# Four-layer graph network pass with gathered messages and one-hot scatter

A Trainium2 kernel in raw Bass, and a series of changes to it. Each change is traced through the code, then its result is given.

For layers 0 to 2, node features are turned into lookup tables by TensorE, copied out of PSUM by ScalarE and VectorE, and stored to DRAM by SP; for layer 3, SP stores the features themselves. For each layer, GpSimd walks the edges in turns of five groups of five 128-edge tiles: it copies a group's indices from `gather_index` into `index_slots` and issues indirect DMAs that fill `rows`. VectorE forms the messages (ScalarE adds a Silu in layer 0), splits them into three BF16 parts and builds one-hot operands, and TensorE sums them into four PSUM banks with matmuls. After each layer, a node update and a normalisation produce the next features. The engines are ordered against each other by named semaphores, whose thresholds in the edge loops are computed from `turn` and `g`; most of the constants at the start come from GpSimd iotas in `big`, counted on `iotas`.

## The inputs

The reference program's inputs, by name, type and shape:

~~~text
x: float32 [12500, 16]
src: int32 [400000]
dst: int32 [400000]
edge_attr_2: float32 [400000, 2]
edge_attr_8: float32 [400000, 8]
edge_type_8: int32 [400000]
edge_weight: float32 [400000]
node_vec1: float32 [12500, 1]
L0_gnn_W_msg_tp: float32 [16, 8, 16]
L0_gnn_W_msg_lin: float32 [16, 16]
L0_gnn_W_upd_tp: float32 [16, 16, 16]
L0_gnn_W_upd_lin: float32 [16, 16]
L1_gnn_edge_emb: float32 [8, 256]
L1_gnn_w_ih: float32 [48, 16]
L1_gnn_w_hh: float32 [48, 16]
L1_gnn_b_ih: float32 [48]
L1_gnn_b_hh: float32 [48]
L2_gnn_W: float32 [16, 16, 16]
~~~

## The kernel

This version passes the check below.

~~~python
import math
from contextlib import ExitStack
import concourse.bass as bass
from concourse import mybir
F32 = mybir.dt.float32
BF16 = mybir.dt.bfloat16
FP16 = mybir.dt.float16
I32 = mybir.dt.int32
ALU = mybir.AluOpType
ACT = mybir.ActivationFunctionType
AX = mybir.AxisListType
P = 128
GROUP = 5
GROUPS = 5
TURN = GROUP * GROUPS
LO = 8
D = 16
BANK = 512
SPLITS = 3
STAT_SLOT = [0, 1, 0, 1, 2]
def gnn_kernel(nc, x, src, dst, attr2, attr8, etype, weight, w_msg_tp, w_msg_lin, w_upd_tp,
               w_upd_lin, emb, w_ih, w_hh, b_ih, b_hh, w_hat, out):
    N = x.shape[0]
    TILES = src.shape[1]
    TURNS = TILES // TURN
    assert TURNS * TURN == TILES
    HI = -(-N // LO)
    COLS = -(-HI // 4)
    CHUNKS = -(-HI // P)
    HIP = CHUNKS * P
    FULL, PART, TAIL = N // LO // P, N // LO % P, N % LO
    J = attr8.shape[2]
    NB = 4
    CELLS = (NB - 1) * (NB - 1)
    NORM_MSG = 1.0 / math.sqrt(D * J)
    NORM_UPD = 1.0 / math.sqrt(D * D)
    NORM_LIN = 1.0 / math.sqrt(D)
    OUTPUT_SCALING = 1.0 / 128.0
    EPS = 1e-5
    B_, K_, C_, D_, E_, H_ = 0.1, 5.0, 1.0, 5.0, 0.9, 0.1
    table0 = nc.dram_tensor("table0", [HIP * LO, J * D], F32).ap()
    table1 = nc.dram_tensor("table1", [HIP * LO * J, D], F32).ap()
    table2 = nc.dram_tensor("table2", [HIP * LO * CELLS, 4 * D], F32).ap()
    table3 = nc.dram_tensor("table3", [HIP * LO, D], F32).ap()
    TABLES = [table0, table1, table2]
    ROW = [J * D, D, 4 * D, D]
    WIDTH = [LO * J * D, LO * J * D, LO * CELLS * 4 * D]
    with ExitStack() as ctx:
        def sb(name, shape, dt=F32):
            return ctx.enter_context(nc.sbuf_tensor(name, shape, dt))
        sems = {}
        def sem(name):
            if name not in sems:
                sems[name] = ctx.enter_context(nc.semaphore(name))
            return sems[name]
        big = sb("big", [P, TILES * J if TILES * J > 25000 else 25000])
        gather_index = sb("gather_index", [P, 2, TILES], I32)
        hi_of_edge = sb("hi_of_edge", [P, TILES])
        lo_of_edge = sb("lo_of_edge", [P, TILES], BF16)
        iota_hi = sb("iota_hi", [P, 4 * COLS], FP16)
        iota_lo = sb("iota_lo", [P, LO], BF16)
        onehot_hi = sb("onehot_hi", [P, GROUP, 4 * COLS], BF16)
        onehot_lo = sb("onehot_lo", [P, GROUP, LO], BF16)
        stationary = sb("stationary", [P, 3, SPLITS, GROUP, LO, D], BF16)
        rows = sb("rows", [P, TURN, P])
        index_slots = sb("index_slots", [P, 2, TURN], I32)
        product = sb("product", [P, GROUP * P])
        msg_pre = sb("msg_pre", [P, GROUP, D])
        msg = sb("msg", [P, GROUP, D])
        rest = sb("rest", [P, GROUP, D])
        parts = sb("parts", [P, SPLITS, GROUP, D], BF16)
        xT = sb("xT", [P, HIP])
        ident = sb("ident", [P, P])
        mask_lo = sb("mask_lo", [P, LO])
        mask_f = sb("mask_f", [P, D])
        zeros = sb("zeros", [P, COLS], BF16)
        small = sb("small", [P, 4, CHUNKS * LO])
        waiter = sb("waiter", [P, 2], F32)
        eps = sb("eps", [P, 1])
        bias = sb("bias", [P, 2, 3])
        bias_sum = sb("bias_sum", [P, 3])
        ps = ctx.enter_context(nc.psum_tensor("ps", [P, 8, BANK], F32))
        acc = ps[:, 0:4, 0:COLS]
        BD_W = 2 * 2048 + P * 8
        block_diag = big[:, 0:BD_W]
        staging = big[:, BD_W:BD_W + 2 * WIDTH[2]].rearrange("p (s w) -> p s w", s=2)
        at = BD_W + 2 * WIDTH[2]
        def node_buffer():
            nonlocal at
            at += HIP
            return big[:, at - HIP:at]
        aggS, aggT, bufA, bufB = (node_buffer() for _ in range(4))
        xN = node_buffer()
        w_rep = big[:, at:at + 640]
        assert at + 640 <= 25000
        ends_i = big[:, at - 4 * HIP:at - 4 * HIP + TILES].bitcast(I32)
        edge_attr8 = big[:, 0:TILES * J].rearrange("p (t j) -> p t j", j=J)
        hat_w = big[:, 0:4 * TILES].rearrange("p (t k) -> p t k", k=4)
        cell = big[:, 0:2 * TILES].rearrange("p (t k) -> p t k", k=2)
        edge_attr2 = big[:, 4 * TILES:6 * TILES].rearrange("p (t k) -> p t k", k=2)
        hat_t1 = big[:, 6 * TILES:7 * TILES]
        hat_t2 = big[:, 7 * TILES:8 * TILES]
        hat_i = big[:, 7 * TILES:8 * TILES].bitcast(I32)
        edge_weight = big[:, 0:TILES]
        def columns(a, c):
            return a[:, c * COLS:(c + 1) * COLS]
        def pieces(layer):
            return WIDTH[layer] // BANK
        block = ctx.enter_context(nc.Block())
        @block.sync
        def _(sp):
            def node_rows(dram, sbuf, store, s):
                ends = [(dram[0:FULL * P * LO, :].rearrange("(c p l) f -> p c (l f)", p=P, l=LO),
                         sbuf[:, 0:FULL * P].rearrange("p (c w) -> p c w", w=P))]
                done = FULL * P * LO
                if PART:
                    ends.append((dram[done:done + PART * LO, :].rearrange("(p l) f -> p (l f)", l=LO),
                                 sbuf[0:PART, FULL * P:(FULL + 1) * P]))
                if TAIL:
                    done += PART * LO
                    ends.append((dram[done:done + TAIL, :].rearrange("(p l) f -> p (l f)", l=TAIL),
                                 sbuf[PART:PART + 1, FULL * P:FULL * P + TAIL * D]))
                for d, s_ in ends:
                    sp.dma_start(d if store else s_, s_ if store else d).then_inc(sem(s), 16)
                return 16 * len(ends)
            def weights(name, dram, to):
                for l in range(LO):
                    sp.dma_start(to[l * D:(l + 1) * D], dram).then_inc(sem(name), 16)
            def store_table(layer):
                t = TABLES[layer].rearrange("(c p l) f -> c p (l f)", c=CHUNKS, p=P)
                for c in range(CHUNKS):
                    sp.wait_ge(sem(f"table{layer}_filled"), pieces(layer) * (c + 1))
                    sp.dma_start(t[c], staging[:, c % 2, 0:WIDTH[layer]]).then_inc(
                        sem(f"table{layer}_stored{c % 2}"), 16)
            def table_stored(layer):
                for s in range(2):
                    sp.wait_ge(sem(f"table{layer}_stored{s}"), 16 * ((CHUNKS + 1 - s) // 2))
            sp.wait_ge(sem("x_cleared"), 1)
            node_rows(x, xN, False, "x_loaded")
            sp.dma_start(ends_i, src).then_inc(sem("ends0_loaded"), 16)
            sp.dma_start(gather_index[:, 0], dst).then_inc(sem("index0_loaded"), 16)
            weights("w_table0_loaded", w_msg_tp, w_rep[:, 0:J * D])
            store_table(0)
            table_stored(0)
            sp.wait_ge(sem("ends0_ready"), 2)
            sp.dma_start(edge_attr8, attr8).then_inc(sem("attr8_loaded"), 16)
            sp.wait_ge(sem("agg0_copied"), 1)
            weights("w_node0_loaded", w_upd_tp, block_diag[:, 4096:4096 + D * D])
            weights("w_node0_loaded", w_msg_lin, w_rep[:, 0:D])
            weights("w_node0_loaded", w_upd_lin, w_rep[:, D:2 * D])
            sp.wait_ge(sem("x1_ready"), 1)
            weights("w_table1_loaded", emb, w_rep[:, 0:J * D])
            sp.dma_start(ends_i, etype).then_inc(sem("index1_loaded"), 16)
            sp.dma_start(gather_index[:, 0], src).then_inc(sem("index1_loaded"), 16)
            sp.wait_ge(sem("index1_ready"), 1)
            sp.dma_start(ends_i, dst).then_inc(sem("ends1_loaded"), 16)
            store_table(1)
            table_stored(1)
            sp.wait_ge(sem("agg1_copied"), 1)
            weights("w_node1_loaded", w_ih, w_rep[:, 0:3 * D])
            weights("w_node1_loaded", w_hh, w_rep[:, 3 * D:6 * D])
            for l in range(LO):
                sp.dma_start(bias[l * D:(l + 1) * D, 0, :], b_ih).then_inc(sem("w_node1_loaded"), 16)
                sp.dma_start(bias[l * D:(l + 1) * D, 1, :], b_hh).then_inc(sem("w_node1_loaded"), 16)
            sp.wait_ge(sem("x2_ready"), 1)
            weights("w_table2_loaded", w_hat, w_rep[:, 0:NB * NB * D])
            sp.dma_start(ends_i, src).then_inc(sem("ends2_loaded"), 16)
            store_table(2)
            table_stored(2)
            sp.wait_ge(sem("ends2_ready"), 2)
            sp.dma_start(edge_attr2, attr2).then_inc(sem("attr2_loaded"), 16)
            sp.dma_start(gather_index[:, 0], dst).then_inc(sem("attr2_loaded"), 16)
            sp.dma_start(hat_i, src).then_inc(sem("attr2_loaded"), 16)
            sp.wait_ge(sem("x3_ready"), 1)
            sp.dma_start(table3.rearrange("(c p l) f -> p c (l f)", p=P, l=LO),
                         xN.rearrange("p (c w) -> p c w", w=P)).then_inc(sem("table3_stored"), 16)
            sp.dma_start(gather_index[:, 0], src).then_inc(sem("index3_loaded"), 16)
            sp.dma_start(gather_index[:, 1], dst).then_inc(sem("index3_loaded"), 16)
            sp.dma_start(edge_weight, weight).then_inc(sem("weight_loaded"), 16)
            sp.wait_ge(sem("x4_ready"), 1)
            n = node_rows(out, xN, True, "out_stored")
            sp.wait_ge(sem("out_stored"), n)
        @block.gpsimd
        def _(pool):
            pool.iota(big[:, 0:P].bitcast(I32), [[1, P]], base=0, channel_multiplier=-1).then_inc(sem("iotas"), 1)
            pool.iota(big[:, P:P + LO].bitcast(I32), [[-D, LO]], base=0, channel_multiplier=1).then_inc(sem("iotas"), 1)
            pool.iota(big[:, 2 * P:2 * P + D].bitcast(I32), [[-1, D]], base=0, channel_multiplier=1).then_inc(sem("iotas"), 1)
            pool.iota(big[:, 3 * P:3 * P + 4 * COLS].bitcast(I32), [[1, 4 * COLS]], base=0, channel_multiplier=0).then_inc(sem("iotas"), 1)
            pool.memset(waiter[:], 0).then_inc(sem("iotas"), 1)
            def gathers(layer, table, ends):
                w = ROW[layer]
                used, copied = sem(f"rows_used{layer}"), sem(f"index_copied{layer}")
                with pool.Fori(0, TURNS) as turn:
                    for g in range(GROUPS):
                        pool.wait_ge(used, turn * GROUPS + g + 1)
                        for e in range(ends):
                            pool.tensor_copy(index_slots[:, e, g * GROUP:(g + 1) * GROUP],
                                             gather_index[:, e, bass.ds(turn * TURN + g * GROUP, GROUP)]
                                             ).then_inc(copied, 1)
                        pool.wait_ge(copied, turn * (GROUPS * (ends + 1)) + g * (ends + 1) + ends)
                        pool.tensor_tensor(waiter[:, 1:2], waiter[:, 0:1], waiter[:, 0:1], ALU.add).then_inc(copied, 1)
                        for e in range(ends):
                            for k in range(g * GROUP, (g + 1) * GROUP):
                                pool.indirect_dma_start(
                                    out=rows[:, k, e * w:(e + 1) * w], out_offset=None, in_=table,
                                    in_offset=bass.IndirectOffsetOnAxis(ap=index_slots[:, e, k:k + 1], axis=0),
                                ).then_inc(sem(f"rows_gathered{layer}_{g}"), 16)
            pool.wait_ge(sem("iotas"), 5)
            for layer in range(4):
                if layer < 3:
                    for s in range(2):
                        pool.wait_ge(sem(f"table{layer}_stored{s}"), 16 * ((CHUNKS + 1 - s) // 2))
                if layer == 0:
                    pool.wait_ge(sem("index0_loaded"), 16)
                if layer == 1:
                    pool.wait_ge(sem("index1_ready"), 1)
                if layer == 2:
                    pool.wait_ge(sem("hat_index_ready"), 1)
                if layer == 3:
                    pool.wait_ge(sem("table3_stored"), 16)
                    pool.wait_ge(sem("index3_loaded"), 32)
                gathers(layer, (TABLES + [table3])[layer], 2 if layer == 3 else 1)
        @block.tensor
        def _(pe):
            def to_feature_major(name, array, ready):
                pe.wait_ge(sem(ready), 1)
                for c in range(CHUNKS):
                    mm = pe.transpose(ps[:, 4 + c // 4, (c % 4) * P:(c % 4 + 1) * P],
                                      array[:, c * P:(c + 1) * P], ident[:])
                mm.then_inc(sem(name), 1)
            def table(layer):
                pe.wait_ge(sem(f"w_table{layer}_ready"), 1)
                pe.wait_ge(sem(f"xT{layer}_ready"), 1)
                n = pieces(layer)
                for k in range(CHUNKS * n):
                    c, q = divmod(k, n)
                    if k >= 4:
                        pe.wait_ge(sem(f"table{layer}_filled"), k - 3)
                    pe.matmul(ps[:, 4 + k % 4, :], lhsT=xT[:, c * P:(c + 1) * P],
                              rhs=block_diag[:, q * BANK:(q + 1) * BANK], start=True, stop=True
                              ).then_inc(sem(f"table{layer}_products"), 1)
            def scatter(layer):
                if layer:
                    pe.wait_ge(sem(f"xT{layer}_ready"), 1)
                used = sem(f"tiles_used{layer}")
                for b in range(4):
                    mm = pe.matmul(ps[:, b, 0:COLS], lhsT=zeros[:, 0:P], rhs=zeros[:], start=True, stop=False)
                mm.then_inc(used, TURN)
                with pe.Fori(0, TURNS) as turn:
                    for g in range(GROUPS):
                        pe.wait_ge(sem(f"stationary_ready{layer}"), turn * (SPLITS * GROUPS) + SPLITS * (g + 1))
                        for t in range(GROUP):
                            pe.wait_ge(sem(f"onehot_ready{layer}"), turn * TURN + g * GROUP + t + 1)
                            for s in range(SPLITS):
                                lhsT = stationary[:, STAT_SLOT[g], s, t].rearrange("p l f -> p (l f)")
                                for b in range(4):
                                    mm = pe.matmul(ps[:, b, 0:COLS], lhsT=lhsT, rhs=columns(onehot_hi[:, t], b),
                                                   start=False, stop=False, skip_group_check=True)
                            mm.then_inc(used, 1)
                for b in range(4):
                    pe.matmul(ps[:, b, 0:COLS], lhsT=zeros[:, 0:P], rhs=zeros[:], start=False, stop=True
                              ).then_inc(sem(f"scatter{layer}_done"), 1)
            def node_products(name, lhsT, rhs, after, count=1):
                for c in range(4):
                    pe.wait_ge(sem(after), count if count > 0 else c + 1)
                    pe.matmul(ps[:, 4 + c, 0:COLS], lhsT=lhsT, rhs=columns(rhs, c), start=True, stop=True
                              ).then_inc(sem(name), 1)
            pe.wait_ge(sem("constants"), 8)
            to_feature_major("x0_transposed", xN, "x_whole")
            table(0)
            scatter(0)
            pe.wait_ge(sem("w_node0_ready"), 1)
            node_products("lin0", block_diag[:, 4096:4096 + P], aggS, "agg0_copied")
            steps = [(c, i) for c in range(4) for i in range(D)]
            pe.wait_ge(sem("lin0_copied"), 4)
            for k in range(len(steps) + 2):
                if k < len(steps):
                    c, i = steps[k]
                    if k >= 4:
                        pe.wait_ge(sem("upd_multiplied"), k - 3)
                    pe.matmul(ps[:, 4 + k % 4, 0:COLS], lhsT=block_diag[:, 2048 + i * P:2048 + (i + 1) * P],
                              rhs=columns(xT, c), start=True, stop=True).then_inc(sem("upd_spread"), 1)
                if k >= 2:
                    c, i = steps[k - 2]
                    pe.wait_ge(sem("upd_multiplied"), k - 1)
                    mm = pe.matmul(ps[:, c, 0:COLS], lhsT=block_diag[:, i * P:(i + 1) * P],
                                   rhs=columns(bufA, (k - 2) % 4), start=(i == 0), stop=(i == D - 1))
                    mm.then_inc(sem("upd_summed"), 1)
            node_products("lin1", block_diag[:, 4096 + P:4096 + 2 * P], aggS, "upd_silu", 4)
            pe.wait_ge(sem("lin1_copied"), 4)
            to_node_major = to_feature_major
            to_node_major("y0_transposed", bufB, "y0_ready")
            to_feature_major("x1_transposed", xN, "x1_ready")
            table(1)
            scatter(1)
            pe.wait_ge(sem("w_node1_ready"), 1)
            pe.wait_ge(sem("agg1_copied"), 1)
            wi = [block_diag[:, k * P:(k + 1) * P] for k in range(3)]
            wh = [block_diag[:, (3 + k) * P:(4 + k) * P] for k in range(3)]
            for gate in range(2):
                for c in range(4):
                    if gate:
                        pe.wait_ge(sem("gates_read"), c + 1)
                    pe.matmul(ps[:, 4 + c, 0:COLS], lhsT=wi[gate], rhs=columns(aggS, c), start=True, stop=False)
                    pe.matmul(ps[:, 4 + c, 0:COLS], lhsT=wh[gate], rhs=columns(xT, c), start=False, stop=True
                              ).then_inc(sem("gates"), 1)
            for c in range(4):
                pe.matmul(ps[:, c, 0:COLS], lhsT=wh[2], rhs=columns(xT, c), start=True, stop=True
                          ).then_inc(sem("gates"), 1)
            for c in range(4):
                pe.wait_ge(sem("gates_read"), 4 + c + 1)
                pe.matmul(ps[:, 4 + c, 0:COLS], lhsT=wi[2], rhs=columns(aggS, c), start=True, stop=True
                          ).then_inc(sem("gates"), 1)
            to_node_major("y1_transposed", bufB, "y1_ready")
            to_feature_major("x2_transposed", xN, "x2_ready")
            table(2)
            scatter(2)
            to_node_major("y2_transposed", bufB, "y2_ready")
            to_feature_major("x3_transposed", xN, "x3_ready")
            scatter(3)
            to_node_major("y3_transposed", bufB, "y3_ready")
        @block.scalar
        def _(act):
            def table(layer):
                n = pieces(layer)
                for k in range(0, CHUNKS * n, 2):
                    c, q = divmod(k, n)
                    if c >= 2:
                        act.wait_ge(sem(f"table{layer}_stored{c % 2}"), 16 * (c // 2))
                    act.wait_ge(sem(f"table{layer}_products"), k + 1)
                    if k:
                        act.wait_ge(sem(f"table{layer}_filled"), k)
                    act.activation(staging[:, c % 2, q * BANK:(q + 1) * BANK], ps[:, 4 + k % 4, :], ACT.Copy,
                                   scale=NORM_MSG if layer == 0 else 1.0).then_inc(sem(f"table{layer}_filled"), 1)
            def std(layer):
                act.wait_ge(sem(f"var{layer}"), 1)
                act.activation(small[:, 2, :], small[:, 1, :], ACT.Sqrt, bias=eps[:, 0:1], scale=1.0 / D
                               ).then_inc(sem(f"std{layer}"), 1)
            act.wait_ge(sem("constants"), 8)
            table(0)
            with act.Fori(0, TURNS) as turn:
                for g in range(GROUPS):
                    act.wait_ge(sem("pre_ready"), turn * GROUPS + g + 1)
                    act.activation(msg[:], msg_pre[:], ACT.Silu).then_inc(sem("silu_ready"), 1)
            for c in range(4):
                act.wait_ge(sem("lin0"), c + 1)
                act.activation(columns(aggT, c), ps[:, 4 + c, 0:COLS], ACT.Copy, scale=NORM_LIN
                               ).then_inc(sem("lin0_copied"), 1)
            for c in range(4):
                act.wait_ge(sem("upd_summed"), D * (c + 1))
                act.activation(columns(aggS, c), ps[:, c, 0:COLS], ACT.Silu, scale=NORM_UPD
                               ).then_inc(sem("upd_silu"), 1)
            std(0)
            table(1)
            act.wait_ge(sem("bias_summed"), 1)
            for gate, to in ((0, aggT), (1, bufA)):
                for c in range(4):
                    act.wait_ge(sem("gates"), 4 * gate + c + 1)
                    act.activation(columns(to, c), ps[:, 4 + c, 0:COLS], ACT.Sigmoid, bias=bias_sum[:, gate:gate + 1]
                                   ).then_inc(sem("gates_read"), 1)
            for c in range(4):
                act.wait_ge(sem("n_summed"), c + 1)
                act.activation(columns(bufB, c), columns(bufB, c), ACT.Tanh, bias=bias[:, 0, 2:3]
                               ).then_inc(sem("n_ready"), 1)
            std(1)
            table(2)
            std(2)
            std(3)
        @block.vector
        def _(dve):
            own = [0]
            def step(ins):
                own[0] += 1
                ins.then_inc(sem("dve_step"), 1)
                dve.wait_ge(sem("dve_step"), own[0])
            def to_feature_major(layer):
                dve.wait_ge(sem(f"x{layer}_transposed"), 1)
                for b in range(-(-CHUNKS // 4)):
                    w = min(BANK, HIP - b * BANK)
                    step(dve.tensor_copy(xT[:, b * BANK:b * BANK + w], ps[:, 4 + b, 0:w]))
                dve.nop().then_inc(sem(f"xT{layer}_ready"), 1)
            def layernorm(layer):
                dve.wait_ge(sem(f"y{layer}_transposed"), 1)
                y = aggT.rearrange("p (n f) -> p n f", f=D)
                sq = bufA.rearrange("p (n f) -> p n f", f=D)
                n = CHUNKS * LO
                for b in range(-(-CHUNKS // 4)):
                    w = min(BANK, HIP - b * BANK)
                    step(dve.tensor_copy(aggT[:, b * BANK:b * BANK + w], ps[:, 4 + b, 0:w]))
                step(dve.tensor_reduce(small[:, 0, :], y, AX.X, ALU.add))
                step(dve.tensor_scalar(small[:, 0, :], small[:, 0, :], 1.0 / D, None, ALU.mult))
                step(dve.tensor_tensor(y, y, small[:, 0, :].unsqueeze(2).to_broadcast([P, n, D]), ALU.subtract))
                step(dve.tensor_tensor(sq, y, y, ALU.mult))
                dve.tensor_reduce(small[:, 1, :], sq, AX.X, ALU.add).then_inc(sem(f"var{layer}"), 1)
                dve.wait_ge(sem(f"std{layer}"), 1)
                step(dve.reciprocal(small[:, 3, :], small[:, 2, :]))
                dve.tensor_tensor(xN.rearrange("p (n f) -> p n f", f=D), y,
                                  small[:, 3, :].unsqueeze(2).to_broadcast([P, n, D]), ALU.mult
                                  ).then_inc(sem(f"x{layer + 1}_ready"), 1)
            def blocks(to, weight, width):
                return dve.tensor_tensor(to.rearrange("p (l k) -> p l k", l=LO),
                                         weight.unsqueeze(1).to_broadcast([P, LO, width]),
                                         mask_lo[:].unsqueeze(2).to_broadcast([P, LO, width]), ALU.mult)
            def edge_ends(layer, loaded, t):
                dve.wait_ge(sem(loaded), 16)
                step(dve.tensor_scalar(hi_of_edge[:].bitcast(I32), t, 3, None, ALU.arith_shift_right))
                step(dve.tensor_scalar(t, t, LO - 1, None, ALU.bitwise_and))
                dve.tensor_copy(hi_of_edge[:], hi_of_edge[:].bitcast(I32)).then_inc(sem(f"ends{layer}_ready"), 1)
                dve.tensor_copy(lo_of_edge[:], t).then_inc(sem(f"ends{layer}_ready"), 1)
                dve.wait_ge(sem(f"ends{layer}_ready"), 2)
            def table(layer):
                n = pieces(layer)
                for k in range(1, CHUNKS * n, 2):
                    c, q = divmod(k, n)
                    if c >= 2:
                        dve.wait_ge(sem(f"table{layer}_stored{c % 2}"), 16 * (c // 2))
                    dve.wait_ge(sem(f"table{layer}_products"), k + 1)
                    dve.wait_ge(sem(f"table{layer}_filled"), k)
                    dve.tensor_scalar(staging[:, c % 2, q * BANK:(q + 1) * BANK], ps[:, 4 + k % 4, :],
                                      NORM_MSG if layer == 0 else 1.0, None, ALU.mult
                                      ).then_inc(sem(f"table{layer}_filled"), 1)
            def edges(layer):
                used, parted = sem(f"rows_used{layer}"), sem(f"parted{layer}")
                split, stat = sem(f"split{layer}"), sem(f"stationary_ready{layer}")
                tiles_used, chain = sem(f"tiles_used{layer}"), sem(f"message_step{layer}")
                dve.memset(rest[:], 0.0).then_inc(used, GROUPS)
                CHAIN = {0: 0, 1: 0, 2: 1, 3: 4}[layer]
                with dve.Fori(0, TURNS) as turn:
                    for g in range(GROUPS):
                        group = turn * GROUPS + g
                        tiles = bass.ds(turn * TURN + g * GROUP, GROUP)
                        ring = slice(g * GROUP, (g + 1) * GROUP)
                        dve.wait_ge(sem(f"rows_gathered{layer}_{g}"),
                                    (turn + 1) * (16 * GROUP * (2 if layer == 3 else 1)))
                        if layer == 0:
                            z = product[:].rearrange("p (t j f) -> p t j f", t=GROUP, j=J)
                            dve.tensor_tensor(z, rows[:, ring, :].rearrange("p t (j f) -> p t j f", j=J),
                                              edge_attr8[:, tiles, :].unsqueeze(3).to_broadcast([P, GROUP, J, D]),
                                              ALU.mult).then_inc(used, 1)
                            dve.wait_ge(used, group + GROUPS + 1)
                            dve.tensor_reduce(msg_pre[:], z.rearrange("p t j f -> p t f j"), AX.X, ALU.add
                                              ).then_inc(sem("pre_ready"), 1)
                            m = msg[:]
                            dve.wait_ge(sem("silu_ready"), group + 1)
                        if layer == 1:
                            m = rows[:, ring, 0:D]
                        if layer == 2:
                            z = product[:, 0:GROUP * 4 * D].rearrange("p (t k f) -> p t k f", t=GROUP, k=4)
                            dve.tensor_tensor(z, rows[:, ring, 0:4 * D].rearrange("p t (k f) -> p t k f", k=4),
                                              hat_w[:, tiles, :].unsqueeze(3).to_broadcast([P, GROUP, 4, D]),
                                              ALU.mult).then_inc(used, 1)
                            dve.wait_ge(used, group + GROUPS + 1)
                            dve.tensor_reduce(msg[:], z.rearrange("p t k f -> p t f k"), AX.X, ALU.add
                                              ).then_inc(chain, 1)
                            dve.wait_ge(chain, group + 1)
                            m = msg[:]
                        if layer == 3:
                            xi, xj = rows[:, ring, 0:D], rows[:, ring, D:2 * D]
                            den = product[:, 0:GROUP * D].rearrange("p (t f) -> p t f", t=GROUP)
                            num = product[:, GROUP * D:2 * GROUP * D].rearrange("p (t f) -> p t f", t=GROUP)
                            dve.tensor_scalar(den, xi, E_, D_, ALU.mult, ALU.add).then_inc(chain, 1)
                            dve.tensor_tensor(num, xi, xj, ALU.mult).then_inc(chain, 1)
                            dve.wait_ge(chain, turn * (CHAIN * GROUPS) + CHAIN * g + 2)
                            dve.scalar_tensor_tensor(out=den, in0=xj, scalar=H_, in1=den, op0=ALU.mult, op1=ALU.add
                                                     ).then_inc(used, 1)
                            dve.tensor_tensor(num, num, edge_weight[:, tiles].unsqueeze(2).to_broadcast([P, GROUP, D]),
                                              ALU.mult).then_inc(chain, 1)
                            dve.wait_ge(used, group + GROUPS + 1)
                            dve.reciprocal(msg_pre[:], den).then_inc(chain, 1)
                            dve.wait_ge(chain, turn * (CHAIN * GROUPS) + CHAIN * g + 4)
                            dve.tensor_tensor(msg[:], num, msg_pre[:], ALU.mult).then_inc(parted, 1)
                            dve.wait_ge(parted, group + 1)
                            m = msg[:]
                        dve.tensor_copy(parts[:, 0], m).then_inc(split, 1)
                        dve.tensor_tensor(onehot_lo[:], lo_of_edge[:, tiles].unsqueeze(2).to_broadcast([P, GROUP, LO]),
                                          iota_lo[:].unsqueeze(1).to_broadcast([P, GROUP, LO]), ALU.is_equal
                                          ).then_inc(split, 1)
                        dve.wait_ge(split, turn * (5 * GROUPS) + 5 * g + 2)
                        dve.tensor_tensor(rest[:], m, parts[:, 0], ALU.subtract).then_inc(split, 1)
                        ins = dve.tensor_tensor(parts[:, 1], m, parts[:, 0], ALU.subtract)
                        ins.then_inc(split, 1)
                        dve.wait_ge(split, turn * (5 * GROUPS) + 5 * g + 4)
                        dve.tensor_tensor(parts[:, 2], rest[:], parts[:, 1], ALU.subtract).then_inc(split, 1)
                        if layer == 1:
                            dve.nop().then_inc(used, 1)
                        dve.wait_ge(tiles_used, turn * TURN + TURN + GROUP * (g - 1))
                        dve.wait_ge(split, turn * (5 * GROUPS) + 5 * g + 5)
                        for s in range(SPLITS):
                            dve.tensor_tensor(stationary[:, STAT_SLOT[g], s],
                                              onehot_lo[:].unsqueeze(3).to_broadcast([P, GROUP, LO, D]),
                                              parts[:, s].unsqueeze(2).to_broadcast([P, GROUP, LO, D]),
                                              ALU.mult).then_inc(stat, 1)
                        for t in range(GROUP):
                            dve.wait_ge(tiles_used, turn * TURN + TURN + GROUP * (g - 1) + t + 1)
                            dve.tensor_scalar(onehot_hi[:, t], iota_hi[:],
                                              hi_of_edge[:, bass.ds(turn * TURN + g * GROUP + t, 1)], None,
                                              ALU.is_equal).then_inc(sem(f"onehot_ready{layer}"), 1)
                        dve.wait_ge(stat, group * SPLITS + SPLITS)
            c = sem("constants")
            dve.memset(zeros[:], 0.0).then_inc(c, 1)
            dve.memset(eps[:], EPS).then_inc(c, 1)
            dve.memset(xN, 0.0).then_inc(sem("x_cleared"), 1)
            dve.wait_ge(sem("iotas"), 5)
            dve.tensor_scalar(ident[:], big[:, 0:P].bitcast(I32), 0, None, ALU.is_equal).then_inc(c, 1)
            v = big[:, P:P + LO].bitcast(I32)
            step(dve.tensor_scalar(v, v, 4, None, ALU.arith_shift_right))
            dve.tensor_scalar(mask_lo[:], v, 0, None, ALU.is_equal).then_inc(c, 1)
            v = big[:, 2 * P:2 * P + D].bitcast(I32)
            step(dve.tensor_scalar(v, v, D - 1, None, ALU.bitwise_and))
            dve.tensor_scalar(mask_f[:], v, 0, None, ALU.is_equal).then_inc(c, 1)
            v = big[:, 3 * P:3 * P + 4 * COLS].bitcast(I32)
            dve.tensor_copy(iota_hi[:], v).then_inc(c, 1)
            dve.tensor_copy(iota_lo[:], v[:, 0:LO]).then_inc(c, 1)
            dve.tensor_copy(small[:, 0, 0:1], v[:, 0:1]).then_inc(c, 1)
            dve.wait_ge(c, 8)
            whole = 16 * (1 + (PART > 0) + (TAIL > 0))
            dve.wait_ge(sem("x_loaded"), whole)
            dve.nop().then_inc(sem("x_whole"), 1)
            edge_ends(0, "ends0_loaded", ends_i)
            dve.wait_ge(sem("w_table0_loaded"), 16 * LO)
            blocks(block_diag[:, 0:WIDTH[0]], w_rep[:, 0:J * D], J * D).then_inc(sem("w_table0_ready"), 1)
            to_feature_major(0)
            table(0)
            dve.wait_ge(sem("attr8_loaded"), 16)
            edges(0)
            dve.wait_ge(sem("scatter0_done"), 4)
            aggS4 = aggS[:, 0:4 * COLS].rearrange("p (b c) -> p b c", b=4)
            dve.tensor_copy(aggS4, acc).then_inc(sem("agg0_copied"), 1)
            dve.wait_ge(sem("w_node0_loaded"), 16 * 3 * LO)
            wu = block_diag[:, 4096:4096 + D * D].rearrange("p (i k) -> p i k", i=D)
            for i in range(D):
                step(blocks(block_diag[:, i * P:(i + 1) * P], wu[:, i], D))
                step(dve.tensor_scalar(block_diag[:, 2048 + i * P:2048 + (i + 1) * P]
                                       .rearrange("p (l k) -> p l k", l=LO),
                                       mask_lo[:].unsqueeze(2).to_broadcast([P, LO, D]), mask_f[:, i:i + 1], None,
                                       ALU.mult))
            step(blocks(block_diag[:, 4096:4096 + P], w_rep[:, 0:D], D))
            blocks(block_diag[:, 4096 + P:4096 + 2 * P], w_rep[:, D:2 * D], D).then_inc(sem("w_node0_ready"), 1)
            for k in range(4 * D):
                dve.wait_ge(sem("upd_spread"), k + 1)
                if k == 0:
                    dve.wait_ge(sem("lin0_copied"), 4)
                if k >= 4:
                    dve.wait_ge(sem("upd_summed"), k - 3)
                dve.tensor_tensor(columns(bufA, k % 4), ps[:, 4 + k % 4, 0:COLS], columns(aggT, k // D), ALU.mult
                                  ).then_inc(sem("upd_multiplied"), 1)
            step(dve.memset(bufB[:, 4 * COLS:HIP], 0.0))
            for c in range(4):
                dve.wait_ge(sem("lin1"), c + 1)
                step(dve.tensor_scalar(columns(bufB, c), ps[:, 4 + c, 0:COLS], NORM_LIN, None, ALU.mult))
                step(dve.scalar_tensor_tensor(out=columns(bufB, c), in0=columns(xT, c), scalar=2.0,
                                              in1=columns(bufB, c), op0=ALU.mult, op1=ALU.add))
                dve.nop().then_inc(sem("lin1_copied"), 1)
            dve.nop().then_inc(sem("y0_ready"), 1)
            layernorm(0)
            to_feature_major(1)
            dve.wait_ge(sem("w_table1_loaded"), 16 * LO)
            blocks(block_diag[:, 0:WIDTH[1]], w_rep[:, 0:J * D], J * D).then_inc(sem("w_table1_ready"), 1)
            dve.wait_ge(sem("index1_loaded"), 32)
            dve.scalar_tensor_tensor(out=gather_index[:, 0], in0=gather_index[:, 0], scalar=float(J),
                                     in1=ends_i, op0=ALU.mult, op1=ALU.add).then_inc(sem("index1_ready"), 1)
            edge_ends(1, "ends1_loaded", ends_i)
            table(1)
            edges(1)
            dve.wait_ge(sem("scatter1_done"), 4)
            dve.tensor_copy(aggS4, acc).then_inc(sem("agg1_copied"), 1)
            dve.wait_ge(sem("w_node1_loaded"), 16 * 4 * LO)
            step(dve.tensor_tensor(bias_sum[:], bias[:, 0], bias[:, 1], ALU.add))
            dve.nop().then_inc(sem("bias_summed"), 1)
            for k in range(6):
                step(blocks(block_diag[:, k * P:(k + 1) * P], w_rep[:, k * D:(k + 1) * D], D))
            step(dve.memset(bufB[:, 4 * COLS:HIP], 0.0))
            dve.nop().then_inc(sem("w_node1_ready"), 1)
            for c in range(4):
                dve.wait_ge(sem("gates"), 8 + c + 1)
                dve.wait_ge(sem("gates_read"), c + 1)
                step(dve.scalar_tensor_tensor(out=columns(bufB, c), in0=ps[:, c, 0:COLS], scalar=bias[:, 1, 2:3],
                                              in1=columns(aggT, c), op0=ALU.add, op1=ALU.mult))
                dve.wait_ge(sem("gates"), 12 + c + 1)
                dve.tensor_tensor(columns(bufB, c), columns(bufB, c), ps[:, 4 + c, 0:COLS], ALU.add
                                  ).then_inc(sem("n_summed"), 1)
            for c in range(4):
                dve.wait_ge(sem("n_ready"), c + 1)
                dve.wait_ge(sem("gates_read"), 4 + c + 1)
                step(dve.tensor_tensor(columns(aggT, c), columns(xT, c), columns(bufB, c), ALU.subtract))
                step(dve.tensor_tensor(columns(aggT, c), columns(aggT, c), columns(bufA, c), ALU.mult))
                step(dve.tensor_tensor(columns(bufB, c), columns(bufB, c), columns(aggT, c), ALU.add))
                step(dve.tensor_tensor(columns(bufB, c), columns(bufB, c), columns(xT, c), ALU.add))
            dve.nop().then_inc(sem("y1_ready"), 1)
            layernorm(1)
            to_feature_major(2)
            dve.wait_ge(sem("w_table2_loaded"), 16 * LO)
            hat = w_rep[:, 0:NB * NB * D].rearrange("p (a b f) -> p a b f", a=NB, b=NB)
            spread = staging[:, 1, 0:CELLS * 4 * D].rearrange("p (a b k f) -> p a b k f", a=NB - 1, b=NB - 1, k=4)
            for k in range(4):
                da, db = divmod(k, 2)
                for a in range(NB - 1):
                    step(dve.tensor_copy(spread[:, a, :, k], hat[:, a + da, db:db + NB - 1]))
            blocks(block_diag[:, 0:WIDTH[2]], staging[:, 1, 0:CELLS * 4 * D], CELLS * 4 * D
                   ).then_inc(sem("w_table2_ready"), 1)
            dve.wait_ge(sem("w_table2_ready"), 1)
            edge_ends(2, "ends2_loaded", ends_i)
            table(2)
            dve.wait_ge(sem("attr2_loaded"), 48)
            step(dve.tensor_scalar(edge_attr2, edge_attr2, -1.0, 1.0, ALU.max, ALU.min))
            step(dve.tensor_scalar(edge_attr2, edge_attr2, 1.0, (NB - 1) / 2.0, ALU.add, ALU.mult))
            step(dve.tensor_scalar(cell, edge_attr2, 1.0, None, ALU.is_ge))
            step(dve.scalar_tensor_tensor(out=cell, in0=edge_attr2, scalar=2.0, in1=cell, op0=ALU.is_ge, op1=ALU.add))
            step(dve.tensor_tensor(edge_attr2, edge_attr2, cell, ALU.subtract))
            step(dve.tensor_scalar(edge_attr2, edge_attr2, 0.0, 1.0, ALU.max, ALU.min))
            step(dve.tensor_tensor(hat_t2, hat_i, gather_index[:, 0], ALU.not_equal))
            step(dve.scalar_tensor_tensor(out=hat_t1, in0=cell[:, :, 0], scalar=float(NB - 1), in1=cell[:, :, 1],
                                          op0=ALU.mult, op1=ALU.add))
            dve.scalar_tensor_tensor(out=gather_index[:, 0], in0=gather_index[:, 0], scalar=float(CELLS), in1=hat_t1,
                                     op0=ALU.mult, op1=ALU.add).then_inc(sem("hat_index_ready"), 1)
            dve.wait_ge(sem("hat_index_ready"), 1)
            step(dve.tensor_tensor(hat_t1, hat_t2, edge_attr2[:, :, 0], ALU.mult))
            step(dve.tensor_tensor(hat_t2, hat_t2, hat_t1, ALU.subtract))
            for right, t in ((1, hat_t1), (0, hat_t2)):
                step(dve.tensor_tensor(hat_w[:, :, 2 * right + 1], t, edge_attr2[:, :, 1], ALU.mult))
                step(dve.tensor_tensor(hat_w[:, :, 2 * right], t, hat_w[:, :, 2 * right + 1], ALU.subtract))
            edges(2)
            dve.wait_ge(sem("scatter2_done"), 4)
            step(dve.memset(bufB[:, 4 * COLS:HIP], 0.0))
            step(dve.tensor_copy(aggS4, acc))
            step(dve.scalar_tensor_tensor(out=bufB[:, 0:4 * COLS], in0=aggS[:, 0:4 * COLS], scalar=OUTPUT_SCALING,
                                          in1=xT[:, 0:4 * COLS], op0=ALU.mult, op1=ALU.add))
            dve.nop().then_inc(sem("y2_ready"), 1)
            layernorm(2)
            to_feature_major(3)
            dve.wait_ge(sem("weight_loaded"), 16)
            edges(3)
            dve.wait_ge(sem("scatter3_done"), 4)
            n4 = slice(0, 4 * COLS)
            step(dve.memset(bufB[:, 4 * COLS:HIP], 0.0))
            step(dve.tensor_copy(aggS4, acc))
            step(dve.tensor_scalar(aggT[:, n4], xT[:, n4], -1.0 / K_, 1.0, ALU.mult, ALU.add))
            step(dve.tensor_tensor(aggT[:, n4], aggT[:, n4], xT[:, n4], ALU.mult))
            step(dve.tensor_scalar(bufA[:, n4], xT[:, n4], 1.0 / C_, -1.0, ALU.mult, ALU.add))
            step(dve.tensor_tensor(aggT[:, n4], aggT[:, n4], bufA[:, n4], ALU.mult))
            step(dve.scalar_tensor_tensor(out=aggT[:, n4], in0=aggT[:, n4], scalar=B_, in1=xT[:, n4],
                                          op0=ALU.add, op1=ALU.add))
            step(dve.tensor_tensor(bufB[:, n4], aggT[:, n4], aggS[:, n4], ALU.add))
            dve.nop().then_inc(sem("y3_ready"), 1)
            layernorm(3)
_INS = ["x", "src", "dst", "attr2", "attr8", "etype", "weight", "w_msg_tp", "w_msg_lin", "w_upd_tp", "w_upd_lin",
        "emb", "w_ih", "w_hh", "b_ih", "b_hh", "w_hat"]
def kernel(**inputs):
    import numpy as _np
    import concourse.bacc as _bacc
    from concourse import mybir as _mybir
    from concourse.bass_utils import run_bass_kernel_spmd as _run
    a = {k: _np.asarray(v) for k, v in inputs.items()}
    E = a["src"].shape[0]
    T = E // 128
    def by_tile(v):
        v = v.reshape((T, 128) + v.shape[1:])
        return _np.ascontiguousarray(_np.moveaxis(v, 0, 1))
    d = a["x"].shape[1]
    laid = {
        "x": a["x"], "src": by_tile(a["src"]), "dst": by_tile(a["dst"]), "attr2": by_tile(a["edge_attr_2"]),
        "attr8": by_tile(a["edge_attr_8"]), "etype": by_tile(a["edge_type_8"]), "weight": by_tile(a["edge_weight"]),
        "w_msg_tp": a["L0_gnn_W_msg_tp"].reshape(d, -1), "w_msg_lin": a["L0_gnn_W_msg_lin"],
        "w_upd_tp": a["L0_gnn_W_upd_tp"].transpose(1, 0, 2).reshape(d, -1), "w_upd_lin": a["L0_gnn_W_upd_lin"],
        "emb": a["L1_gnn_edge_emb"].reshape(-1, d, d).transpose(2, 0, 1).reshape(d, -1),
        "w_ih": a["L1_gnn_w_ih"].T, "w_hh": a["L1_gnn_w_hh"].T,
        "b_ih": a["L1_gnn_b_ih"].reshape(3, d).T, "b_hh": a["L1_gnn_b_hh"].reshape(3, d).T,
        "w_hat": a["L2_gnn_W"].transpose(1, 0, 2).reshape(d, -1),
    }
    nc = _bacc.Bacc("TRN2", target_bir_lowering=False, num_devices=1)
    arrays, args = {}, []
    for name in _INS:
        v = _np.ascontiguousarray(laid[name])
        arrays[f"in_{name}"] = v
        args.append(nc.dram_tensor(f"in_{name}", v.shape, _mybir.dt.from_np(v.dtype), kind="ExternalInput").ap())
    args.append(nc.dram_tensor("out_x", a["x"].shape, _mybir.dt.float32, kind="ExternalOutput").ap())
    gnn_kernel(nc, *args)
    r = _run(nc, [arrays], core_ids=[0])
    return r.results[0]["out_x"]
~~~

## The check

Each version is built for the chip and then run in the instruction-level simulator with its race detector on. The run must end, and the outputs must be finite and agree with the reference within bounds. A version can fail by a data race (a PSUM bank conflict among them), a semaphore race, a deadlock, NaN or inf, wrong values, a read of memory that it has not written, or a refusal by the build. The simulator fills memory that was never written with NaN and refuses most reads of bytes that still belong to an earlier tile.

## Change 1, to the kernel above

~~~diff
--- before.py
+++ after.py
@@ -75,7 +75,6 @@
         mask_f = sb("mask_f", [P, D])
         zeros = sb("zeros", [P, COLS], BF16)
         small = sb("small", [P, 4, CHUNKS * LO])
-        waiter = sb("waiter", [P, 2], F32)
         eps = sb("eps", [P, 1])
         bias = sb("bias", [P, 2, 3])
         bias_sum = sb("bias_sum", [P, 3])
@@ -186,7 +185,6 @@
             pool.iota(big[:, P:P + LO].bitcast(I32), [[-D, LO]], base=0, channel_multiplier=1).then_inc(sem("iotas"), 1)
             pool.iota(big[:, 2 * P:2 * P + D].bitcast(I32), [[-1, D]], base=0, channel_multiplier=1).then_inc(sem("iotas"), 1)
             pool.iota(big[:, 3 * P:3 * P + 4 * COLS].bitcast(I32), [[1, 4 * COLS]], base=0, channel_multiplier=0).then_inc(sem("iotas"), 1)
-            pool.memset(waiter[:], 0).then_inc(sem("iotas"), 1)
             def gathers(layer, table, ends):
                 w = ROW[layer]
                 used, copied = sem(f"rows_used{layer}"), sem(f"index_copied{layer}")
@@ -197,15 +195,14 @@
                             pool.tensor_copy(index_slots[:, e, g * GROUP:(g + 1) * GROUP],
                                              gather_index[:, e, bass.ds(turn * TURN + g * GROUP, GROUP)]
                                              ).then_inc(copied, 1)
-                        pool.wait_ge(copied, turn * (GROUPS * (ends + 1)) + g * (ends + 1) + ends)
-                        pool.tensor_tensor(waiter[:, 1:2], waiter[:, 0:1], waiter[:, 0:1], ALU.add).then_inc(copied, 1)
+                        pool.wait_ge(copied, turn * (GROUPS * ends) + (g + 1) * ends)
+                        pool.wait_ge(sem("iotas"), 4)
                         for e in range(ends):
                             for k in range(g * GROUP, (g + 1) * GROUP):
                                 pool.indirect_dma_start(
                                     out=rows[:, k, e * w:(e + 1) * w], out_offset=None, in_=table,
                                     in_offset=bass.IndirectOffsetOnAxis(ap=index_slots[:, e, k:k + 1], axis=0),
                                 ).then_inc(sem(f"rows_gathered{layer}_{g}"), 16)
-            pool.wait_ge(sem("iotas"), 5)
             for layer in range(4):
                 if layer < 3:
                     for s in range(2):
@@ -500,7 +497,7 @@
             dve.memset(zeros[:], 0.0).then_inc(c, 1)
             dve.memset(eps[:], EPS).then_inc(c, 1)
             dve.memset(xN, 0.0).then_inc(sem("x_cleared"), 1)
-            dve.wait_ge(sem("iotas"), 5)
+            dve.wait_ge(sem("iotas"), 4)
             dve.tensor_scalar(ident[:], big[:, 0:P].bitcast(I32), 0, None, ALU.is_equal).then_inc(c, 1)
             v = big[:, P:P + LO].bitcast(I32)
             step(dve.tensor_scalar(v, v, 4, None, ALU.arith_shift_right))
~~~

The change removes `waiter` with its memset and per-group add, recounts the `copied` wait, moves GpSimd's `iotas` wait into `gathers` at 4, and lowers VectorE's `iotas` wait to 4. Two things are to be checked: whether the new `copied` threshold is reached only when the group's `index_slots` copies have landed, and whether every remaining wait on `iotas` matches the increments still posted.

Each group now adds to `copied` only through its `ends` copies into `index_slots`, 1 apiece. Through group `g` of a turn they have posted turn * 5 * ends + (g + 1) * ends. The line `pool.wait_ge(copied, turn * (GROUPS * ends) + (g + 1) * ends)` asks for that sum: 1 at the first group with `ends` 1, and 10 at the last group of turn 0 with `ends` 2. The threshold is the whole total, so no copy can be outstanding when it is met. The Trainium skill's page "DMA: Bandwidth & Descriptors" places a DMA's semaphore wait on the issuing sequencer before dispatch, so the indirect DMAs follow the copies.

Four `pool.iota` lines remain, each posting 1 to `iotas`. The remaining waits are `dve.wait_ge(sem("iotas"), 4)` and `pool.wait_ge(sem("iotas"), 4)`, while the wait ahead of `for layer in range(4):` is deleted. Both ask for 4 of 4, and a compare already met passes again in every later group. The declaration, memset and add of `waiter` all go together, so no use is left dangling.

Verdict: it passes the check.

Result: the version passed the check.

## Change 2, to the kernel above

~~~diff
--- before.py
+++ after.py
@@ -205,7 +205,6 @@
                                     out=rows[:, k, e * w:(e + 1) * w], out_offset=None, in_=table,
                                     in_offset=bass.IndirectOffsetOnAxis(ap=index_slots[:, e, k:k + 1], axis=0),
                                 ).then_inc(sem(f"rows_gathered{layer}_{g}"), 16)
-            pool.wait_ge(sem("iotas"), 5)
             for layer in range(4):
                 if layer < 3:
                     for s in range(2):
@@ -500,7 +499,7 @@
             dve.memset(zeros[:], 0.0).then_inc(c, 1)
             dve.memset(eps[:], EPS).then_inc(c, 1)
             dve.memset(xN, 0.0).then_inc(sem("x_cleared"), 1)
-            dve.wait_ge(sem("iotas"), 5)
+            dve.wait_ge(sem("iotas"), 4)
             dve.tensor_scalar(ident[:], big[:, 0:P].bitcast(I32), 0, None, ALU.is_equal).then_inc(c, 1)
             v = big[:, P:P + LO].bitcast(I32)
             step(dve.tensor_scalar(v, v, 4, None, ALU.arith_shift_right))
~~~

The change removes GpSimd's `iotas` wait ahead of the loop over layers and lowers VectorE's `iotas` wait from 5 to 4. Two things are to be checked: whether VectorE's wait at 4 guarantees that all four iota results in `big` have landed, and whether some wait orders the memset of `waiter` before the first `tensor_tensor` that reads it.

Five GpSimd instructions post to `iotas`: four `pool.iota` lines, then `pool.memset(waiter[:], 0).then_inc(sem("iotas"), 1)`. The Trainium skill's page "GPSIMD Engine Reference" says that a Q7 core starts the next instruction when its share of the present one is finished, and that an instruction completes when all eight cores are done. The memset, last of the five in the stream, therefore cannot complete ahead of an iota. The first four increments are the iotas', and VectorE's wait at 4 covers all four regions of `big`.

The first add on `waiter` stands behind `pool.wait_ge(copied, turn * (GROUPS * (ends + 1)) + g * (ends + 1) + ends)`, which for turn 0, group 0, `ends` 1 asks for 1. That increment comes from a `pool.tensor_copy` issued after the memset. Once the copy is complete on all eight cores, each core has already finished its part of the memset. Memset and add also both cover 128 partitions, so each core reads only partitions that it wrote itself. The add finds initialised data.

Verdict: it passes the check.

Result: the version passed the check.

## Change 3, on top of change 1

~~~diff
--- before.py
+++ after.py
@@ -196,7 +196,6 @@
                                              gather_index[:, e, bass.ds(turn * TURN + g * GROUP, GROUP)]
                                              ).then_inc(copied, 1)
                         pool.wait_ge(copied, turn * (GROUPS * ends) + (g + 1) * ends)
-                        pool.wait_ge(sem("iotas"), 4)
                         for e in range(ends):
                             for k in range(g * GROUP, (g + 1) * GROUP):
                                 pool.indirect_dma_start(
~~~

The change removes the wait for `iotas` to reach 4 that stood in `gathers` between the `copied` wait and the indirect DMAs. Two things are to be checked: whether the `copied` wait alone orders each group's `index_slots` copies before the indirect DMAs that read them, and whether the iota writes to `big` are still ordered before every later access of those columns.

Per group, `ends` copies post `ends` increments to `copied`, and the wait names turn * (GROUPS * ends) + (g + 1) * ends, the full total through this group. Turn 0, group 4 with `ends` 2 gives 10 posted and 10 required. Meeting it needs every copy, and the indirect DMAs are the next instructions. They read `index_slots` and write `rows`; neither lies in `big`, so the iota results play no part in them.

The iotas write `big` columns from 0 up to 3 * 128 + 4 * COLS, inside `block_diag`, which spans 5120 columns. VectorE reads them after `dve.wait_ge(sem("iotas"), 4)`, which asks for all four increments, and `dve.wait_ge(c, 8)` closes those reads before `blocks` overwrites the columns. `staging` starts at column 5120, and `xN`, `ends_i` and `w_rep` lie above 14336, so the early loads miss them. SP's `edge_attr8` load does cover column 0, but it follows `sp.wait_ge(sem("ends0_ready"), 2)`, posted by VectorE past its `iotas` wait. Every later access is ordered.

Verdict: it passes the check.

Result: the version passed the check.
